# A change to a kernel

A Trainium2 kernel in raw Bass. Each change is traced through the code before it is run; then its result is given, and at the end why.

## The inputs

From the reference program:

~~~python
kernel_name = 'mk_flamingo_gated_d1_seqx_r2_0164e8'
~~~

The reference program's inputs, by name, type and shape:

~~~text
x: float32 [4, 2048, 512]
ctx_768: float32 [4, 77, 384]
g_xattn: float32 [1]
g_ffn: float32 [1]
L0_xattn_Wq: float32 [512, 1024]
L0_xattn_Wk: float32 [384, 1024]
L0_xattn_Wv: float32 [384, 1024]
L0_xattn_Wo: float32 [1024, 512]
L0_xattn_bo: float32 [512]
L0_ffn_W: float32 [8, 512, 512]
L0_ffn_b: float32 [8, 512]
L0_ffn_logits: float32 [8]
L0_ffn_u: float32 [8]
~~~

## The kernel

This version passes the check below. Parts that the changes do not touch are left out, as marked.

~~~python
from contextlib import ExitStack
import concourse.bass as bass
from concourse import mybir
ALU = mybir.AluOpType
ACT = mybir.ActivationFunctionType
AX = mybir.AxisListType
F32 = mybir.dt.float32
F16 = mybir.dt.float16
U32 = mybir.dt.uint32
P = 128
HEADS = 16
DH = 64
# ... lines 13 to 18 left out
def flamingo_layer(nc, x, ctx_in, g_xattn, g_ffn, wq, wk, wv, wo, bo, ffn_w, ffn_b, logits, u, out):
    B, SQ, D = x.shape
    _, J, CD = ctx_in.shape
    ID = HEADS * DH
    HJ = HEADS * J
    NOPS = ffn_w.shape[0]
    KT = D // P
    CT = CD // P
    HP = ID // P
    BJ = B * J
    NQ = SQ // P
    NC = -(-HJ // P)
    PW = 2 * J
    BODY = (NC - 1) * P
    TAIL = HJ - BODY
    TH = TAIL // 2
    LOW = NC * P
    KEYS = 2 * NC * P
    assert TAIL % 2 == 0 and TAIL + TH <= P
    assert (HP - 1) * PW + J > BODY >= (HP - 1) * PW and BODY + TH >= HJ - J
    HB = 512 // J
    BANKS = [(h, min(h + HB, HEADS)) for h in range(0, HEADS, HB)]
    NT = B * NQ
    FIRST = 6
    LOOPS = (NT - 3 - FIRST) // B
    assert B == 4 and D == 512 and len(BANKS) == 3
    with ExitStack() as stack:
        def sb(name, shape, dt=F32):
            return stack.enter_context(nc.sbuf_tensor(name, shape, dt))
        def sem(name):
            return stack.enter_context(nc.semaphore(name))
        class Carve:
            def __init__(self, base):
                self.base, self.at = base, 0
            def take(self, words):
                self.at += words
                return self.base[:, self.at - words:self.at]
        A_WORDS = KT * B * HJ
        SLOT_WORDS = B * KEYS // 2
        fold_area = sb("fold_area", [P, KT * SLOT_WORDS])
        a_split = fold_area[:, 0:A_WORDS].bitcast(F16).rearrange("p (k s b n) -> p k s b n", s=2, k=KT, b=B)
        slots = fold_area[:, :].bitcast(F16).rearrange("p (t b n) -> p t b n", t=KT, b=B)
        wf_raw = fold_area[:, (KT - 1) * SLOT_WORDS:(KT - 1) * SLOT_WORDS + KT * D].rearrange("p (k n) -> p k n", k=KT)
        vw_area = sb("vw_area", [P, KT * SLOT_WORDS])
        vw = vw_area[:, :].bitcast(F16).rearrange("p (t b c n) -> p t b c n", t=KT, b=B, n=P)
        c = Carve(vw_area)
        wv_raw = c.take(CT * ID).rearrange("p (k n) -> p k n", k=CT)
        ctx_raw = c.take(B * CD)[0:J, :].rearrange("p (b n) -> p b n", b=B)
        assert c.at <= SLOT_WORDS
        c.at = 2 * SLOT_WORDS
        wk_raw = c.take(CT * ID).rearrange("p (k n) -> p k n", k=CT)
        ctxT = c.take(CT * BJ).rearrange("p (k n) -> p k n", k=CT)
        assert c.at <= 3 * SLOT_WORDS
        c.at = 3 * SLOT_WORDS
        wq_raw = c.take(KT * ID).rearrange("p (k n) -> p k n", k=KT)
        assert c.at <= 4 * SLOT_WORDS
        early = sb("early", [P, HP * D + HP * BJ])
        c = Carve(early)
        wo_raw = c.take(HP * D).rearrange("p (h n) -> p h n", h=HP)
        vT = c.take(HP * BJ).rearrange("p (h n) -> p h n", h=HP)
        c = Carve(early)
        xin = c.take(2 * D).rearrange("p (r n) -> p r n", r=2)
        xn = c.take(D)
        xs = c.take(D).bitcast(F16).rearrange("p (s n) -> p s n", s=2)
        xT = c.take(2 * D).bitcast(F16).rearrange("p (r s k n) -> p r s k n", r=2, s=2, k=KT)
# ... lines 84 to 93 stand in the diff
        x2T = c.take(D).bitcast(F16).rearrange("p (s k n) -> p s k n", s=2, k=KT)
        outb = c.take(2 * D).rearrange("p (r n) -> p r n", r=2)
        probs = c.take(HJ)
        ps = c.take(KEYS // 2).bitcast(F16)
        pT = c.take(KEYS // 2).bitcast(F16).rearrange("p (c n) -> p c n", n=P)
        assert c.at <= HP * D + HP * BJ
        pT_last = fold_area[:, 0:KEYS // 2].bitcast(F16).rearrange("p (c n) -> p c n", n=P)
        wf_split = sb("wf_split", [P, KT * D])[:, :].bitcast(F16).rearrange("p (s k n) -> p s k n", s=2, k=KT)
        ident = sb("ident", [P, P])
        pick_area = sb("pick_area", [P, 88])
        pick, pick_idx = pick_area[0:1, 0:80], pick_area[0:1, 80:88].bitcast(U32)
# ... lines 105 to 107 left out
        VV, WO, KK, WQ, WF = range(5)
# ... lines 109 to 123 left out
        banks = stack.enter_context(nc.psum_tensor("banks", [P, 8, 512], F32))
        s_ps = [banks[:, 0:3, :], banks[:, 5:8, :]]
        o_ps, f_ps = banks[:, 3, :], banks[:, 4, :]
        ctx_loaded, wf_loaded, small_loaded, gates_loaded, bias_loaded = (
            sem("ctx_loaded"), sem("wf_loaded"), sem("small_loaded"), sem("gates_loaded"), sem("bias_loaded"))
        wv_loaded, wo_loaded, wq_loaded, wk_loaded = ([sem(f"{w}_loaded{n}") for n in range(2)] for w in ("wv", "wo", "wq", "wk"))
        ident_zero, ident_ready, floor_set, consts_set, pads_set = (
            sem("ident_zero"), sem("ident_ready"), sem("floor_set"), sem("consts_set"), sem("pads_set"))
        ctxT_done, ctxT_copied = sem("ctxT_done"), sem("ctxT_copied")
        v_done, v_copied, v_scaled, v_scaled_end = sem("v_done"), sem("v_copied"), sem("v_scaled"), sem("v_scaled_end")
        k_done, k_copied = sem("k_done"), sem("k_copied")
        parts_ready, amax_ready, amax_spread, pow_step = (
            [sem(f"{w}{m}") for m in range(5)] for w in ("parts_ready", "amax_ready", "amax_spread", "pow_step"))
        scale_v_ready, scale_q_ready, scale_f_ready = sem("scale_v_ready"), sem("scale_q_ready"), sem("scale_f_ready")
        wqT_done, wqT_even, wqT_odd = sem("wqT_done"), sem("wqT_even"), sem("wqT_odd")
# ... lines 139 to 144 stand in the diff
            sem("exp_scale_ready"), sem("o_scale_ready"), sem("f_scale_ready"), sem("bias_ready"))
        x_loaded = [sem(f"x_loaded{r}") for r in range(2)]
        turn_due = sem("turn_due")
        out_stored = [sem(f"out_stored{r}") for r in range(2)]
        x_stats, x_var, ve1_ready, x_rstd, xn_ready, res_ready = (
            sem("x_stats"), sem("x_var"), sem("ve1_ready"), sem("x_rstd"), sem("xn_ready"), sem("res_ready"))
        x_hi, x_lo, xT_turned = sem("x_hi"), sem("x_lo"), sem("xT_turned")
        s_done, mx_ready, shifted, exp_done = sem("s_done"), sem("mx_ready"), sem("shifted"), sem("exp_done")
        sum_ready, rsum_ready, p_ready, p_hi, p_lo, pT_turned, pad_zeroed = (
            sem("sum_ready"), sem("rsum_ready"), sem("p_ready"), sem("p_hi"), sem("p_lo"), sem("pT_turned"), sem("pad_zeroed"))
        p_tail, pT_parts = sem("p_tail"), [sem(f"pT_part{i}") for i in range(3)]
        o_done, x2_ready, x2_stats, x2_var, ve2_ready, x2_rstd, x2n_ready, x2b_ready = (
            sem("o_done"), sem("x2_ready"), sem("x2_stats"), sem("x2_var"), sem("ve2_ready"), sem("x2_rstd"), sem("x2n_ready"), sem("x2b_ready"))
        x2_hi, x2_lo, x2T_turned, f_done, out_ready = (
            sem("x2_hi"), sem("x2_lo"), sem("x2T_turned"), sem("f_done"), sem("out_ready"))
        block = stack.enter_context(nc.Block())
        def tile(q, b, lag):
            return q + (b + lag) // B, (b + lag) % B
        def valid(q):
            return not isinstance(q, int) or 0 <= q < NQ
        def nth(q, b, per=1):
            return q * (B * per) + b * per
        def positive(q, b, back):
            return not isinstance(q, int) or q * B + b - back >= 0
        def is_last(q, b):
            return isinstance(q, int) and q * B + b == NT - 1
# ... lines 171 to 182 left out
        def x2_place(q, b):
            return xT[:, 0] if is_last(q, b) else x2T
        def steps(eng, step):
            for n in range(FIRST):
                step(*tile(0, 0, n))
            with eng.Fori(FIRST // B, FIRST // B + LOOPS) as q:
                for n in range(B):
                    step(*tile(q, FIRST % B, n))
            for n in range(FIRST + LOOPS * B, NT + 3):
                step(*tile(0, 0, n))
        UNITS = KT * HP
# ... lines 194 to 206 stand in the diff
            return banks[:, first + e, 0:BJ].rearrange("p (b j) -> p b j", b=B)[:, :, start:stop]
        LAST_LOWS = [(0, 0, BODY - (HP - 1) * PW, LOW), (0, BODY - (HP - 1) * PW, J, TAIL),
                     (1, 0, BODY + TH - (HJ - J), TAIL), (1, BODY + TH - (HJ - J), J, LOW + TAIL - TH)]
        def low(lo, value, scale, hi):
            return nc.vector.scalar_tensor_tensor(out=lo, in0=value, scalar=scale, in1=hi, op0=ALU.mult, op1=ALU.subtract)
        @block.sync
        def _(sp):
            sp.dma_start(ctx_raw, ctx_in.rearrange("b j d -> j b d")).then_inc(ctx_loaded, 16)
            sp.dma_start(pick[0:1, 0:NOPS], logits.rearrange("(a n) -> a n", a=1)).then_inc(small_loaded, 16)
            sp.dma_start(pick[0:1, 8:8 + NOPS], u.rearrange("(a n) -> a n", a=1)).then_inc(small_loaded, 16)
            for n in range(2):
                cols = slice(n * ID // 2, (n + 1) * ID // 2)
                sp.dma_start(wv_raw[:, :, cols], wv.rearrange("(k p) n -> p k n", p=P)[:, :, cols]).then_inc(wv_loaded[n], 16)
            for n in range(2):
                rows = slice(n * HP // 2, (n + 1) * HP // 2)
                sp.dma_start(wo_raw[:, rows, :], wo.rearrange("(h p) n -> p h n", p=P)[:, rows, :]).then_inc(wo_loaded[n], 16)
            for n in range(2):
                cols = slice(n * ID // 2, (n + 1) * ID // 2)
                sp.dma_start(wk_raw[:, :, cols], wk.rearrange("(k p) n -> p k n", p=P)[:, :, cols]).then_inc(wk_loaded[n], 16)
            sp.wait_ge(idx_ready, 1)
            op = sp.value_load(pick_idx[0:1, 0:1], min_val=0, max_val=NOPS - 1)
            sp.dma_start(wf_raw, ffn_w[bass.ds(op, 1), :, :].rearrange("o (k p) n -> p (o k) n", p=P)).then_inc(wf_loaded, 16)
            for n in range(2):
                rows = slice(n * KT // 2, (n + 1) * KT // 2)
                sp.dma_start(wq_raw[:, rows, :], wq.rearrange("(k p) n -> p k n", p=P)[:, rows, :]).then_inc(wq_loaded[n], 16)
            def due(semaphore, count):
                sp.wait_ge(semaphore, count)
                sp.sem_inc(turn_due, 1)
            def turn_x(q1, b1):
                due(x_lo, nth(q1, b1) + 1)
                if positive(q1, b1, 2):
                    due(s_done, nth(q1, b1, len(BANKS)) - len(BANKS))
                sp.dma_start_transpose(xT[:, b1 % 2].rearrange("p s k n -> p (s k) n"),
                                       xs.rearrange("p s n -> p (s n)")).then_inc(xT_turned, 16)
            def load_x(ql, bl):
                sp.wait_ge(res_ready, nth(ql, bl) - 1)
                sp.dma_start(xin[:, bl % 2, :], x[bl, bass.ds(ql * P, P), :]).then_inc(x_loaded[bl % 2], 16)
# ... lines 244 to 250 stand in the diff
                if t == 2:
                    sp.wait_ge(k_done, HP)
                if t == 3:
                    sp.wait_ge(wqT_done, HP)
                    sp.wait_ge(parts_ready[WQ], 2)
                for b in range(B):
# ... lines 257 to 267 stand in the diff
                q2, b2 = tile(q, b, -2)
                q3, b3 = tile(q, b, -3)
                ql, bl = tile(q, b, 3)
                def store():
                    sp.wait_ge(out_ready, nth(q3, b3) + 1)
                    sp.dma_start(out[b3, bass.ds(q3 * P, P), :], outb[:, b3 % 2, :]).then_inc(out_stored[b3 % 2], 16)
                if valid(q3) and valid(q):
                    store()
                if valid(q2):
                    if positive(q2, b2, 1) and not is_last(q2, b2):
                        due(f_done, nth(q2, b2))
                    due(x2_lo, nth(q2, b2) + 1)
                    turned = x2_place(q2, b2)
                    sp.dma_start_transpose(turned.rearrange("p s k n -> p (s k) n"),
# ... lines 282 to 284 left out
                if valid(q1) and not is_first(q, b):
                    turn_x(q1, b1)
# ... lines 287 to 290 left out
                if valid(q):
                    *early, last = pieces(q, b)
                    turned = probs_place(q, b)
                    if not positive(q, b, 1):
                        sp.wait_ge(pad_zeroed, 1)
                    elif not early:
                        due(o_done, nth(q, b))
                    for piece in early:
                        for s, half_ready in enumerate((p_hi, p_lo)):
                            due(half_ready, pieces_done(q, b, piece))
                            sp.dma_start_transpose(turned[:, s * NC:s * NC + EARLY, :],
                                                   ps[:, s * LOW:s * LOW + EARLY * P]).then_inc(pT_parts[s], 16)
                    due(p_tail, nth(q, b) + 1)
                    if early:
                        sp.dma_start_transpose(turned[:, EARLY:NC, :], ps[:, EARLY * P:LOW]).then_inc(pT_parts[2], 16)
                    due(p_lo, pieces_done(q, b, last))
                    start = NC + EARLY if early else 0
                    sp.dma_start_transpose(turned[:, start:, :], ps[:, start * P:]).then_inc(pT_turned, 16)
            steps(sp, step)
            for r in range(2):
                sp.wait_ge(out_stored[r], 16 * (NT // 2))
        @block.gpsimd
        def _(pool):
# ... lines 314 to 322 left out
            pool.wait_ge(consts_set, 2)
            def x_scale(q1, b1):
                pool.wait_ge(x_var, nth(q1, b1) + 1)
                nc.gpsimd.tensor_tensor(ve1, mv1[:, 1:2], eps, ALU.add).then_inc(ve1_ready, 1)
                pool.wait_ge(ve1_ready, nth(q1, b1) + 1)
                nc.gpsimd.tensor_tensor(rstd1, ve1, neg_half, ALU.pow).then_inc(x_rstd, 1)
            def residual(q1, b1):
                if positive(q1, b1, 4):
                    pool.wait_ge(out_ready, nth(q1, b1) - 3)
                nc.gpsimd.tensor_tensor(res[:, b1, :], xin[:, b1 % 2, :], bias[:, 0, :], ALU.add).then_inc(res_ready, 1)
            def pads(first, end):
# ... lines 334 to 357 stand in the diff
                q1, b1 = tile(q, b, 1)
                q2, b2 = tile(q, b, -2)
                if valid(q2):
                    pool.wait_ge(x2_var, nth(q2, b2) + 1)
                    nc.gpsimd.tensor_tensor(ve2, mv2[:, 1:2], eps, ALU.add).then_inc(ve2_ready, 1)
                    pool.wait_ge(ve2_ready, nth(q2, b2) + 1)
                    nc.gpsimd.tensor_tensor(rstd2, ve2, neg_half, ALU.pow).then_inc(x2_rstd, 1)
                if valid(q1):
                    if not isinstance(q, int) or nth(q1, b1) > 1:
                        x_scale(q1, b1)
                    residual(q1, b1)
                if valid(q2):
                    pool.wait_ge(x2n_ready, nth(q2, b2) + 1)
                    nc.gpsimd.tensor_tensor(res[:, b2, :], res[:, b2, :], bias[:, 1, :], ALU.add).then_inc(x2b_ready, 1)
            steps(pool, step)
        @block.scalar
        def _(act):
            for b in range(B):
                act.wait_ge(ctxT_done, b + 1)
                nc.scalar.copy(ctxT[:, :, b * J:(b + 1) * J],
                               banks[:, b, 0:CT * J].rearrange("p (k n) -> p k n", k=CT)).then_inc(ctxT_copied, 1)
# ... lines 379 to 392 left out
                nc.scalar.activation(xs[:, 0, :], xn, ACT.Copy, scale=2.0 ** XN_BITS).then_inc(x_hi, 1)
            for h in range(0, HP, 2):
                act.wait_ge(v_done, h + 2)
                nc.scalar.copy(vT[:, h:h + 2, :], banks[:, h:h + 2, 0:BJ]).then_inc(v_copied, 1)
            def copy_k(h):
                act.wait_ge(k_done, h + 2)
                nc.scalar.copy(kT[:, h:h + 2, :], banks[:, k_bank(h):k_bank(h) + 2, 0:BJ]).then_inc(k_copied, 1)
            act.wait_ge(scale_v_ready, 1)
            act.wait_ge(v_copied, HP // 2)
            nc.scalar.activation(vT[:, 5:HP, :], vT[:, 5:HP, :], ACT.Copy, scale=scale_v).then_inc(v_scaled_end, 1)
            copy_k(0)
# ... lines 404 to 422 stand in the diff
            for h in range(0, HP, 2):
                act.wait_ge(wqT_done, h + 1)
                nc.scalar.activation(wqT[:, h, :], banks[:, WQ_BANKS[h], :], ACT.Copy, scale=scale_q).then_inc(wqT_even, 1)
            for k in range(KT):
                act.wait_ge(vw_turned[k], 16 * B)
# ... lines 428 to 434 stand in the diff
                        x_high(0, 1)
            act.wait_ge(exp_scale_ready, 1)
            def step(q, b):
                q1, b1 = tile(q, b, 1)
                q2, b2 = tile(q, b, -2)
                if valid(q2):
                    act.wait_ge(x2n_ready, nth(q2, b2) + 1)
                    if positive(q2, b2, 1):
                        act.wait_ge(x2T_turned, nth(q2, b2, 16))
                    nc.scalar.activation(x2s[:, 0, :], x2n, ACT.Copy, scale=2.0 ** XN_BITS).then_inc(x2_hi, 1)
                first = is_first(q, b)
# ... lines 446 to 449 left out
                if valid(q):
# ... lines 451 to 456 left out
                    nc.scalar.copy(ps.rearrange("p (s n) -> p s n", s=2)[:, :, HJ:HJ + TH],
                                   ps[:, BODY:HJ].rearrange("p (s n) -> p s n", s=2)).then_inc(p_tail, 1)
            NB = len(BANKS)
            def exponentials(q, b, k):
                cols = slice(BANKS[k][0] * J, BANKS[k][1] * J)
                act.wait_ge(shifted, nth(q, b, NB) + k + 1)
                nc.scalar.activation(probs[:, cols], probs[:, cols], ACT.Exp, scale=exp_scale).then_inc(exp_done, 1)
# ... lines 464 to 477 left out
        def _(dve):
# ... lines 479 to 482 left out
            nc.vector.tensor_scalar(shifted_logits, draw_logits, pick[0:1, 34:35], None, ALU.subtract).then_inc(pick_step, 1)
            dve.wait_ge(pick_step, 6)
            nc.vector.tensor_scalar(pick[0:1, 56:64], shifted_logits, pick[0:1, 33:34], None, ALU.subtract).then_inc(pick_step, 1)
            dve.wait_ge(pick_step, 7)
            nc.vector.tensor_tensor(pick[0:1, 64:72], pick[0:1, 56:64], pick[0:1, 48:56], ALU.subtract).then_inc(pick_step, 1)
# ... lines 488 to 491 left out
            def part(m, n, data):
                return nc.vector.tensor_reduce(part_of(m, n), data, AX.XY, ALU.max, apply_absolute_value=True).then_inc(parts_ready[m], 1)
            def largest(m):
                dve.wait_ge(parts_ready[m], PARTS[m])
                nc.vector.reduce_max(amax[:, m:m + 1], parts_of(m), AX.X).then_inc(amax_ready[m], 1)
            def power_of_two(m, bank):
                dve.wait_ge(amax_spread[m], 1)
                nc.vector.reduce_max(top[:, m:m + 1], banks[:, bank, 0:P], AX.X).then_inc(pow_step[m], 1)
                dve.wait_ge(pow_step[m], 1)
                nc.vector.tensor_scalar(pow2[:, m:m + 1].bitcast(U32), top[:, m:m + 1].bitcast(U32), 0x7F800000, None,
                                        ALU.bitwise_and).then_inc(pow_step[m], 1)
                dve.wait_ge(pow_step[m], 2)
                nc.vector.reciprocal(rcp[:, m:m + 1], pow2[:, m:m + 1]).then_inc(pow_step[m], 1)
            def x_moments(q1, b1):
                dve.wait_ge(x_loaded[b1 % 2], (q1 * 2 + b1 // 2 + 1) * 16)
                nc.vector.bn_stats(bn1, xin[:, b1 % 2, :]).then_inc(x_stats, 1)
            def x_variance():
                nc.vector.bn_aggr(mv1, bn1).then_inc(x_var, 1)
            def x_normalized(q1, b1):
                dve.wait_ge(x_rstd, nth(q1, b1) + 1)
                nc.vector.tensor_scalar(xn, xin[:, b1 % 2, :], mv1[:, 0:1], rstd1, ALU.subtract, ALU.mult).then_inc(xn_ready, 1)
            def x_low(q1, b1):
# ... lines 514 to 521 stand in the diff
            dve.wait_ge(floor_set, 1)
            value_part(0)
            for n in range(2):
                dve.wait_ge(wo_loaded[n], 16)
                part(WO, n, wo_raw[:, n * HP // 2:(n + 1) * HP // 2, :])
            largest(WO)
            value_part(1)
# ... lines 529 to 536 stand in the diff
                                           op0=ALU.mult, op1=ALU.mult).then_inc(scale_v_ready, 1)
# ... lines 538 to 550 stand in the diff
                                            pair_of_heads(slots[:, t, :, cols]), ALU.subtract).then_inc(vwT_lo, 1)
                else:
                    for e, start, stop, beyond in LAST_LOWS:
                        key = (HEADS - 2 + e) * J
                        nc.vector.tensor_tensor(slots[:, t, :, key + beyond + start:key + beyond + stop], one_bank(first, e, start, stop),
                                                slots[:, t, :, key + start:key + stop], ALU.subtract).then_inc(vwT_lo, 1)
# ... lines 557 to 568 stand in the diff
                        dve.wait_ge(pow_step[KK], 3)
                        dve.wait_ge(pow_step[WQ], 3)
# ... lines 571 to 586 stand in the diff
            for k in range(KT):
                dve.wait_ge(vw_turned[k], 16 * B)
# ... lines 589 to 597 stand in the diff
                        dve.wait_ge(x_stats, 1)
                        x_variance()
                    if v == 4:
                        x_normalized(0, 0)
                    if v == 6:
                        x_low(0, 0)
                    if v == 8:
                        x_moments(0, 1)
                    if v == 9:
                        dve.wait_ge(x_stats, 2)
                        x_variance()
# ... lines 609 to 613 left out
            nc.vector.scalar_tensor_tensor(out=exp_scale, in0=pow2[:, KK:KK + 1], scalar=back * 2.0 ** -XN_BITS * DH ** -0.5,
                                           in1=pow2[:, WQ:WQ + 1], op0=ALU.mult, op1=ALU.mult).then_inc(exp_scale_ready, 1)
            nc.vector.scalar_tensor_tensor(out=back_o, in0=pow2[:, VV:VV + 1], scalar=back * 2.0 ** -PROB_BITS,
                                           in1=pow2[:, WO:WO + 1], op0=ALU.mult, op1=ALU.mult).then_inc(o_scale_ready, 1)
            dve.wait_ge(gate_ready, 1)
            nc.vector.scalar_tensor_tensor(out=f_scale, in0=pow2[:, WF:WF + 1], scalar=2.0 ** (-WF_BITS - XN_BITS),
# ... lines 620 to 625 left out
            def step(q, b):
# ... lines 627 to 634 left out
                def shift(k):
                    h0, h1 = BANKS[k]
                    dve.wait_ge(mx_ready, nth(q, b, NB) + k + 1)
                    nc.vector.tensor_tensor(by_head(probs[:, h0 * J:h1 * J]), by_head(s_ps[b % 2][:, k, 0:(h1 - h0) * J]),
                                            mx[:, h0:h1].unsqueeze(2).to_broadcast([P, h1 - h0, J]), ALU.subtract).then_inc(shifted, 1)
# ... lines 640 to 650 left out
                def probs_low(piece):
                    h0, h1 = heads_of(piece)
                    dve.wait_ge(p_hi, pieces_done(q, b, piece))
                    low(ps[:, LOW + h0 * J:LOW + h1 * J], probs[:, h0 * J:h1 * J], 2.0 ** PROB_BITS,
                        ps[:, h0 * J:h1 * J]).then_inc(p_lo, 1)
                def output():
# ... lines 657 to 662 left out
                    nc.vector.scalar_tensor_tensor(out=outb[:, b3 % 2, :], in0=f_ps, scalar=f_scale, in1=res[:, b3, :],
                                                   op0=ALU.mult, op1=ALU.add).then_inc(out_ready, 1)
                def attention_sum():
# ... lines 666 to 669 left out
                    nc.vector.scalar_tensor_tensor(out=res[:, bp, :], in0=o_ps, scalar=o_scale, in1=res[:, bp, :],
                                                   op0=ALU.mult, op1=ALU.add).then_inc(x2_ready, 1)
                    dve.wait_ge(x2_ready, nth(qp, bp) + 1)
                    nc.vector.bn_stats(bn2, res[:, bp, :]).then_inc(x2_stats, 1)
# ... lines 674 to 690 left out
                if valid(q2):
                    dve.wait_ge(x2_rstd, nth(q2, b2) + 1)
                    nc.vector.tensor_scalar(x2n, res[:, b2, :], mv2[:, 0:1], rstd2, ALU.subtract, ALU.mult).then_inc(x2n_ready, 1)
# ... lines 694 to 723 left out
        def _(pe):
            def split_products(ps, lhs, rhs, first, last):
                for n, (l, r) in enumerate(((0, 0), (0, 1), (1, 0))):
                    mm = nc.tensor.matmul(ps, lhs(l), rhs(r), start=first and n == 0, stop=last and n == 2)
                return mm
            pe.wait_ge(ident_ready, 1)
            pe.wait_ge(ctx_loaded, 16)
            for b in range(B):
                for k in range(CT):
                    mm = nc.tensor.transpose(banks[:, b, k * J:(k + 1) * J], ctx_raw[:, b, k * P:(k + 1) * P], ident[0:J, 0:J])
                mm.then_inc(ctxT_done, 1)
            pe.wait_ge(ctxT_copied, B)
            for h in range(HP):
                if h % (HP // 2) == 0:
                    pe.wait_ge(wv_loaded[h // (HP // 2)], 16)
                for k in range(CT):
                    mm = nc.tensor.matmul(banks[:, h, 0:BJ], wv_raw[:, k, h * P:(h + 1) * P], ctxT[:, k, :],
                                          start=k == 0, stop=k == CT - 1)
                mm.then_inc(v_done, 1)
# ... lines 743 to 770 stand in the diff
                    nc.tensor.matmul(banks[:, first + e, 0:BJ], weights[rows, h, t * P:(t + 1) * P], data[rows, h, :],
                                     start=True, stop=True).then_inc(done, 1)
            for t in range(KT):
# ... lines 774 to 780 stand in the diff
                    if u == 1:
                        pe.wait_ge(pow_step[WO], 1)
                    if u == 2:
                        pe.wait_ge(v_scaled, 2)
                        pe.wait_ge(k_copied, 1)
# ... lines 786 to 798 stand in the diff
                            spread(KK, 6)
                            spread(WQ, 7)
                        if h == 5:
                            pe.wait_ge(pow_step[KK], 1)
                            for n in range(2):
                                pe.wait_ge(wq_loaded[n], 16)
                            query_turned(0)
                        if h == 6:
# ... lines 807 to 813 stand in the diff
                    v = k * HP + h
                    if v < 4:
# ... lines 816 to 830 stand in the diff
                    mm.then_inc(s_done, 1)
            def attention(q, b):
                *early, last = pieces(q, b)
                turned = probs_place(q, b)
                turns = 16 if not positive(q, b, 1) else 32
                if early:
                    for s in range(2):
                        pe.wait_ge(pT_parts[s], turns)
                else:
                    pe.wait_ge(pT_turned, nth(q, b, 16) + 16)
# ... lines 841 to 847 stand in the diff
                    if early and ch == EARLY:
                        pe.wait_ge(pT_parts[2], turns)
                        pe.wait_ge(pT_turned, nth(q, b, 16) + 16)
                    split_products(o_ps, lambda s: turned[:, s * NC + ch, :], lambda s: vw[:, :, b, s * NC + ch, :], ch == 0, False)
                for ch in (NC - 1, 2 * NC - 1):
                    mm = nc.tensor.matmul(o_ps, turned[0:TAIL + TH, ch, :], vw[0:TAIL + TH, :, b, ch, :],
                                          start=False, stop=ch == 2 * NC - 1)
                mm.then_inc(o_done, 1)
            def ffn(q, b):
                pe.wait_ge(x2T_turned, nth(q, b, 16) + 16)
                if positive(q, b, 1):
# ... lines 859 to 864 left out
                for k in range(KT):
                    mm = split_products(f_ps, lambda s: turned[:, s, k, :], lambda s: wf_split[:, s, k, :], k == 0, k == KT - 1)
                mm.then_inc(f_done, 1)
# ... lines 868 to 895 left out
~~~

## The check

Each version is built for the chip and then run in the instruction-level simulator with its race detector on. The run must end, and the outputs must be finite and agree with the reference within bounds. A version can fail by a data race, a semaphore race, a deadlock, NaN or inf, wrong values, a read of memory that it has not written, or a refusal by the build. The simulator fills memory that was never written with NaN and refuses most reads of bytes that still belong to an earlier tile.

## Change 1, to the kernel above

~~~diff
--- before.py
+++ after.py
@@ -84,10 +84,13 @@
         res = c.take(4 * D).rearrange("p (r n) -> p r n", r=4)
         bias = c.take(2 * D).rearrange("p (k n) -> p k n", k=2)
         assert c.at <= HP * D + HP * BJ
+        k_stage = res[:, 2:4, :].rearrange("p r n -> p (r n)")[:, 0:2 * BJ].rearrange("p (e n) -> p e n", e=2)
         late = sb("late", [P, HP * D + HP * BJ])
         c = Carve(late)
         kT = c.take(HP * BJ).rearrange("p (h n) -> p h n", h=HP)
         wqT = c.take(HP * D).rearrange("p (h n) -> p h n", h=HP)
+        c.at = HP * BJ
+        v_stage = c.take(4 * BJ).rearrange("p (r e n) -> p r e n", r=2, e=2)
         c = Carve(late)
         x2n = c.take(D)
         x2s = c.take(D).bitcast(F16).rearrange("p (s n) -> p s n", s=2)
@@ -139,6 +142,8 @@
         wf_scaled, wf_hi, wf_lo = sem("wf_scaled"), sem("wf_hi"), sem("wf_lo")
         a_done, a_hi, a_lo = sem("a_done"), sem("a_hi"), sem("a_lo")
         vwT_done, vwT_hi, vwT_tail, vwT_lo = sem("vwT_done"), sem("vwT_hi"), sem("vwT_tail"), sem("vwT_lo")
+        v_staged, v_stage_hi, v_stage_lo = sem("v_staged"), sem("v_stage_hi"), sem("v_stage_lo")
+        k_staged, k_stage_hi, k_stage_lo = sem("k_staged"), sem("k_stage_hi"), sem("k_stage_lo")
         vw_turned = [sem(f"vw_turned{t}") for t in range(KT)]
         pick_step, idx_ready, gate_ready = sem("pick_step"), sem("idx_ready"), sem("gate_ready")
         exp_scale_ready, o_scale_ready, f_scale_ready, bias_ready = (
@@ -194,13 +199,22 @@
         V_BANKS = [0, 4, 2]
         A_BANKS = [6, 2, 0, 4]
         WQ_BANKS = [6, 7, 2, 3, 0, 1, 4, 5]
-        LOWS = [*range(HP), HP + 3]
+        LOWS = 4
+        STAGED_EACH = 5
         def k_bank(h):
             return 2 + h if h < 2 else 6 + h % 2
+        def staged(u):
+            return u % STAGED_EACH == STAGED_EACH - 1
+        def staged_before(u):
+            return u // STAGED_EACH
+        def highs_after(u):
+            return u + 1 - staged_before(u + 1)
         def lows_after(u):
-            return u // HP * LOWS[HP] + LOWS[u % HP + 1]
+            return highs_after(u) + (u + 1) // HP * (LOWS - 1)
         def pair_banks(first):
             return banks[:, first:first + 2, 0:BJ].rearrange("p e (b j) -> p e b j", b=B)
+        def pair_of_stage(stage):
+            return stage.rearrange("p e (b j) -> p e b j", b=B)
         def pair_of_heads(cols):
             return cols.rearrange("p b (e j) -> p e b j", e=2)
         def one_bank(first, e, start, stop):
@@ -244,7 +258,8 @@
             def turn_values(t):
                 sp.wait_ge(pads_set, 1 if t < KT - 1 else 2)
                 sp.wait_ge(vwT_tail, t + 1)
-                sp.wait_ge(vwT_lo, (t + 1) * LOWS[HP])
+                sp.wait_ge(vwT_lo, lows_after((t + 1) * HP - 1))
+                sp.wait_ge(v_stage_lo, staged_before((t + 1) * HP))
                 if t == 0:
                     sp.wait_ge(v_done, HP)
                     sp.wait_ge(ctxT_done, B)
@@ -257,11 +272,11 @@
                     sp.dma_start_transpose(vw[:, t, b, :, :], slots[:, t, b, :]).then_inc(vw_turned[t], 16)
             for t in range(KT - 1):
                 turn_values(t)
-            turn_x(0, 0)
             sp.wait_ge(vwT_done, 2 * UNITS)
             sp.dma_start(bias[:, 0, :], bo.rearrange("(a n) -> a n", a=1).to_broadcast([P, D])).then_inc(bias_loaded, 16)
             sp.dma_start(bias[:, 1, :], ffn_b[bass.ds(op, 1), :].to_broadcast([P, D])).then_inc(bias_loaded, 16)
             turn_values(KT - 1)
+            turn_x(0, 0)
             turn_x(0, 1)
             def step(q, b):
                 q1, b1 = tile(q, b, 1)
@@ -334,24 +349,51 @@
                 return slots[:, first:end].rearrange("p t b (s n) -> p (t b s) n", s=2)[:, :, BODY + TAIL + TH:LOW]
             nc.gpsimd.memset(pads(0, KT - 1), 0.0).then_inc(pads_set, 1)
             wf_flat = wf_raw.rearrange("p k n -> p (k n)")
+            def staged_value(n):
+                t, h = divmod((n + 1) * STAGED_EACH - 1, HP)
+                value = pair_of_stage(v_stage[:, n % 2, :, :])
+                hi, lo = (pair_of_heads(slots[:, t, :, at + h * PW:at + (h + 1) * PW]) for at in (0, LOW))
+                pool.wait_ge(v_staged, n + 1)
+                nc.gpsimd.tensor_copy(hi, value).then_inc(v_stage_hi, 1)
+                pool.wait_ge(v_stage_hi, n + 1)
+                nc.gpsimd.tensor_tensor(lo, value, hi, ALU.subtract).then_inc(v_stage_lo, 1)
+            def staged_key(n):
+                k, h = divmod((n + 1) * STAGED_EACH - 1, HP)
+                value = pair_of_stage(k_stage)
+                hi, lo = (pair_of_heads(a_split[:, k, s, :, h * PW:(h + 1) * PW]) for s in range(2))
+                pool.wait_ge(vw_turned[k], 16 * B)
+                pool.wait_ge(k_staged, n + 1)
+                nc.gpsimd.tensor_copy(hi, value).then_inc(k_stage_hi, 1)
+                pool.wait_ge(k_stage_hi, n + 1)
+                nc.gpsimd.tensor_tensor(lo, value, hi, ALU.subtract).then_inc(k_stage_lo, 1)
+            staged_value(0)
             pool.wait_ge(scale_f_ready, 1)
             nc.gpsimd.tensor_tensor(wf_flat, wf_flat, scale_f.to_broadcast([P, KT * D]), ALU.mult).then_inc(wf_scaled, 1)
+            staged_value(1)
             pool.wait_ge(wf_scaled, 1)
             pool.wait_ge(wf_hi, 1)
             nc.gpsimd.tensor_tensor(wf_split[:, 1, :, :].rearrange("p k n -> p (k n)"), wf_flat,
                                     wf_split[:, 0, :, :].rearrange("p k n -> p (k n)"), ALU.subtract).then_inc(wf_lo, 1)
             pool.wait_ge(wf_lo, 1)
             nc.gpsimd.memset(pads(KT - 1, KT), 0.0).then_inc(pads_set, 1)
+            for n in range(2, staged_before(UNITS)):
+                staged_value(n)
+            staged_key(0)
             x_scale(0, 0)
+            staged_key(1)
             x_scale(0, 1)
+            staged_key(2)
             pool.wait_ge(bias_loaded, 32)
             pool.wait_ge(gate_ready, 1)
             for k in range(2):
                 nc.gpsimd.tensor_tensor(bias[:, k, :], bias[:, k, :], gates[:, k:k + 1].to_broadcast([P, D]), ALU.mult).then_inc(bias_ready, 1)
             pool.wait_ge(bias_ready, 2)
+            staged_key(3)
             pool.wait_ge(x_loaded[0], 16)
             residual(0, 0)
             pool.wait_ge(x_loaded[1], 16)
+            for n in range(4, staged_before(UNITS)):
+                staged_key(n)
             pool.wait_ge(a_done, 2 * UNITS)
             nc.gpsimd.memset(ps.rearrange("p (s n) -> p s n", s=2)[:, :, BODY + TAIL + TH:LOW], 0.0).then_inc(pad_zeroed, 1)
             def step(q, b):
@@ -404,19 +446,25 @@
             def value_high(t, h):
                 u = t * HP + h
                 act.wait_ge(vwT_done, 2 * (u + 1))
-                nc.scalar.copy(pair_of_heads(slots[:, t, :, h * PW:(h + 1) * PW]), pair_banks(V_BANKS[u % 3])).then_inc(vwT_hi, 1)
+                if staged(u):
+                    n = staged_before(u)
+                    if n >= 2:
+                        act.wait_ge(v_stage_lo, n - 1)
+                    nc.scalar.copy(v_stage[:, n % 2, :, :], banks[:, V_BANKS[u % 3]:V_BANKS[u % 3] + 2, 0:BJ]).then_inc(v_staged, 1)
+                else:
+                    nc.scalar.copy(pair_of_heads(slots[:, t, :, h * PW:(h + 1) * PW]), pair_banks(V_BANKS[u % 3])).then_inc(vwT_hi, 1)
             for t in range(KT):
                 if t == KT - 1:
                     act.wait_ge(wf_lo, 1)
                 for h in range(HP):
                     value_high(t, h)
-                act.wait_ge(vwT_hi, (t + 1) * HP)
+                    if t < KT - 1 and h == 3:
+                        copy_k(2 * t + 2)
+                    if (t, h) == (1, 4):
+                        act.wait_ge(wf_scaled, 1)
+                        nc.scalar.copy(wf_split[:, 0, :, :], wf_raw).then_inc(wf_hi, 1)
+                act.wait_ge(vwT_hi, highs_after((t + 1) * HP - 1))
                 nc.scalar.copy(slots[:, t, :, LOW + BODY:LOW + BODY + TAIL], slots[:, t, :, BODY:HJ]).then_inc(vwT_tail, 1)
-                if t < KT - 1:
-                    copy_k(2 * t + 2)
-                if t == 0:
-                    act.wait_ge(wf_scaled, 1)
-                    nc.scalar.copy(wf_split[:, 0, :, :], wf_raw).then_inc(wf_hi, 1)
             for r in range(2):
                 act.dma_start(xin[:, r, :], x[r, 0:P, :]).then_inc(x_loaded[r], 16)
             act.wait_ge(scale_q_ready, 1)
@@ -428,7 +476,13 @@
                 for h in range(HP):
                     v = k * HP + h
                     act.wait_ge(a_done, 2 * (v + 1))
-                    nc.scalar.copy(pair_of_heads(a_split[:, k, 0, :, h * PW:(h + 1) * PW]), pair_banks(A_BANKS[v % 4])).then_inc(a_hi, 1)
+                    if staged(v):
+                        n = staged_before(v)
+                        if n:
+                            act.wait_ge(k_stage_lo, n)
+                        nc.scalar.copy(k_stage, banks[:, A_BANKS[v % 4]:A_BANKS[v % 4] + 2, 0:BJ]).then_inc(k_staged, 1)
+                    else:
+                        nc.scalar.copy(pair_of_heads(a_split[:, k, 0, :, h * PW:(h + 1) * PW]), pair_banks(A_BANKS[v % 4])).then_inc(a_hi, 1)
                     if v == 5:
                         x_high(0, 0)
                     if v == 22:
@@ -514,8 +568,8 @@
                 dve.wait_ge(x_hi, nth(q1, b1) + 1)
                 low(xs[:, 1, :], xn, 2.0 ** XN_BITS, xs[:, 0, :]).then_inc(x_lo, 1)
             def value_part(n):
-                dve.wait_ge(v_copied, n + 1)
-                part(VV, n, vT[:, 2 * n:2 * n + 2, :])
+                dve.wait_ge(v_done, 2 * n + 2)
+                part(VV, n, banks[:, 2 * n:2 * n + 2, 0:BJ])
             def key_part(n):
                 dve.wait_ge(k_copied, n + 1)
                 part(KK, n, kT[:, 2 * n:2 * n + 2, :])
@@ -529,8 +583,8 @@
             value_part(2)
             value_part(3)
             largest(VV)
-            power_of_two(WO, 4)
-            power_of_two(VV, 0)
+            power_of_two(WO, 0)
+            power_of_two(VV, 4)
             dve.wait_ge(pow_step[WO], 3)
             dve.wait_ge(pow_step[VV], 3)
             nc.vector.scalar_tensor_tensor(out=scale_v, in0=rcp[:, VV:VV + 1], scalar=2.0 ** FOLD_BITS, in1=rcp[:, WO:WO + 1],
@@ -538,13 +592,12 @@
             dve.wait_ge(scale_v_ready, 1)
             for h0, h1 in ((0, 2), (2, 5)):
                 nc.vector.tensor_scalar(vT[:, h0:h1, :], vT[:, h0:h1, :], scale_v, None, ALU.mult).then_inc(v_scaled, 1)
-            dve.wait_ge(wf_loaded, 16)
-            part(WF, 0, wf_raw)
-            largest(WF)
             def value_low(t, h):
                 u = t * HP + h
+                if staged(u):
+                    return
                 first = V_BANKS[u % 3]
-                dve.wait_ge(vwT_hi, u + 1)
+                dve.wait_ge(vwT_hi, highs_after(u))
                 if h < HP - 1:
                     cols = slice(h * PW, (h + 1) * PW)
                     nc.vector.tensor_tensor(pair_of_heads(slots[:, t, :, LOW + h * PW:LOW + (h + 1) * PW]), pair_banks(first),
@@ -557,12 +610,24 @@
             for t in range(KT):
                 for h in range(HP):
                     value_low(t, h)
-                    if (t, h) == (0, 1):
+                    if (t, h) == (0, 2):
+                        dve.wait_ge(wf_loaded, 16)
+                        part(WF, 0, wf_raw)
+                        largest(WF)
+                    if (t, h) == (0, 3):
+                        key_part(0)
+                    if (t, h) == (0, 6):
                         power_of_two(WF, 7)
                         dve.wait_ge(pow_step[WF], 3)
                         nc.vector.tensor_scalar(scale_f, rcp[:, WF:WF + 1], 2.0 ** WF_BITS, None, ALU.mult).then_inc(scale_f_ready, 1)
-                    if (t, h) == (0, 3):
-                        key_part(0)
+                    if 0 < t < KT - 1 and h == 3:
+                        dve.wait_ge(wq_loaded[t - 1], 16)
+                        part(WQ, t - 1, wq_raw[:, (t - 1) * KT // 2:t * KT // 2, :])
+                    if t < KT - 1 and h == 6:
+                        key_part(t + 1)
+                    if (t, h) == (2, 6):
+                        largest(WQ)
+                        largest(KK)
                     if (t, h) == (KT - 1, 3):
                         power_of_two(KK, 6)
                         power_of_two(WQ, 7)
@@ -571,16 +636,6 @@
                         nc.vector.scalar_tensor_tensor(out=scale_q, in0=rcp[:, KK:KK + 1], scalar=2.0 ** FOLD_BITS, in1=rcp[:, WQ:WQ + 1],
                                                        op0=ALU.mult, op1=ALU.mult).then_inc(scale_q_ready, 1)
                         dve.wait_ge(scale_q_ready, 1)
-                    if t == 1 and h in (2, 5):
-                        n = h // 3
-                        dve.wait_ge(wq_loaded[n], 16)
-                        part(WQ, n, wq_raw[:, n * KT // 2:(n + 1) * KT // 2, :])
-                if t < KT - 1:
-                    key_part(t + 1)
-                if t == 1:
-                    largest(WQ)
-                if t == 2:
-                    largest(KK)
             for h in range(1, HP, 2):
                 dve.wait_ge(wqT_done, h + 1)
                 nc.vector.tensor_scalar(wqT[:, h, :], banks[:, WQ_BANKS[h], :], scale_q, None, ALU.mult).then_inc(wqT_odd, 1)
@@ -589,9 +644,10 @@
                 for h in range(HP):
                     v = k * HP + h
                     cols = slice(h * PW, (h + 1) * PW)
-                    dve.wait_ge(a_hi, v + 1)
-                    nc.vector.tensor_tensor(pair_of_heads(a_split[:, k, 1, :, cols]), pair_banks(A_BANKS[v % 4]),
-                                            pair_of_heads(a_split[:, k, 0, :, cols]), ALU.subtract).then_inc(a_lo, 1)
+                    if not staged(v):
+                        dve.wait_ge(a_hi, highs_after(v))
+                        nc.vector.tensor_tensor(pair_of_heads(a_split[:, k, 1, :, cols]), pair_banks(A_BANKS[v % 4]),
+                                                pair_of_heads(a_split[:, k, 0, :, cols]), ALU.subtract).then_inc(a_lo, 1)
                     if v == 1:
                         x_moments(0, 0)
                     if v == 2:
@@ -743,28 +799,37 @@
             def spread(m, bank):
                 pe.wait_ge(amax_ready[m], 1)
                 nc.tensor.transpose(banks[:, bank, 0:P], amax[:, m:m + 1].to_broadcast([P, P]), ident[:, :]).then_inc(amax_spread[m], 1)
-            def key_piece(h, k):
-                if k == 0 and h % (HP // 2) == 0:
+            def keys_of(h):
+                if h % (HP // 2) == 0:
                     pe.wait_ge(wk_loaded[h // (HP // 2)], 16)
-                if k == 0 and h == 2:
+                if h == 2:
                     pe.wait_ge(v_copied, HP // 2)
-                if k == 0 and h >= 4:
+                if h >= 4 and h % 2 == 0:
                     pe.wait_ge(k_copied, h // 2)
-                mm = nc.tensor.matmul(banks[:, k_bank(h), 0:BJ], wk_raw[:, k, h * P:(h + 1) * P], ctxT[:, k, :],
-                                      start=k == 0, stop=k == CT - 1)
-                if k == CT - 1:
-                    mm.then_inc(k_done, 1)
-            pe.wait_ge(v_copied, 3)
-            spread(WO, 4)
-            for k in range(CT):
-                key_piece(0, k)
-            spread(VV, 0)
-            for k in range(CT):
-                key_piece(1, k)
+                for k in range(CT):
+                    mm = nc.tensor.matmul(banks[:, k_bank(h), 0:BJ], wk_raw[:, k, h * P:(h + 1) * P], ctxT[:, k, :],
+                                          start=k == 0, stop=k == CT - 1)
+                mm.then_inc(k_done, 1)
+            pe.wait_ge(v_copied, 2)
+            spread(WO, 0)
+            pe.wait_ge(parts_ready[VV], 2)
+            keys_of(0)
+            spread(VV, 4)
+            keys_of(1)
             def query_turned(h):
                 for k in range(KT):
                     mm = nc.tensor.transpose(banks[:, WQ_BANKS[h], k * P:(k + 1) * P], wq_raw[:, k, h * P:(h + 1) * P], ident[:, :])
                 mm.then_inc(wqT_done, 1)
+            def value_bank_free(u):
+                if staged(u):
+                    pe.wait_ge(v_staged, staged_before(u) + 1)
+                else:
+                    pe.wait_ge(vwT_lo, lows_after(u))
+            def key_bank_free(v):
+                if staged(v):
+                    pe.wait_ge(k_staged, staged_before(v) + 1)
+                else:
+                    pe.wait_ge(a_lo, highs_after(v))
             def unit(first, weights, data, t, h, done):
                 for e in range(2):
                     rows = slice(DH * e, DH * e + DH)
@@ -774,7 +839,7 @@
                 for h in range(HP):
                     u = t * HP + h
                     if u >= 3:
-                        pe.wait_ge(vwT_lo, lows_after(u - 3))
+                        value_bank_free(u - 3)
                     if u == 0:
                         pe.wait_ge(v_scaled, 1)
                         pe.wait_ge(pow_step[VV], 1)
@@ -786,13 +851,14 @@
                     if u == 5:
                         pe.wait_ge(v_scaled_end, 1)
                     unit(V_BANKS[u % 3], wo_raw, vT, t, h, vwT_done)
-                    if u == 0:
-                        pe.wait_ge(v_copied, HP // 2)
+                    if t < KT - 1 and h == 3:
+                        for hk in (2 + 2 * t, 3 + 2 * t):
+                            keys_of(hk)
+                    if (t, h) == (0, 5):
+                        pe.wait_ge(k_copied, 2)
                         spread(WF, 7)
-                    if u == 1:
+                    if (t, h) == (1, 0):
                         pe.wait_ge(pow_step[WF], 1)
-                    if t < KT - 1 and h % 4:
-                        key_piece(2 + 2 * t + h // 4, h % 4 - 1)
                     if t == KT - 1:
                         if h == 3:
                             pe.wait_ge(k_copied, HP // 2)
@@ -807,7 +873,7 @@
                             pe.wait_ge(pow_step[WQ], 1)
                             query_turned(1)
             for h in range(2, HP):
-                pe.wait_ge(vwT_lo, lows_after(UNITS - 4 + h // 2))
+                value_bank_free(UNITS - 4 + h // 2)
                 query_turned(h)
             for k in range(KT):
                 for h in range(HP):
@@ -816,15 +882,18 @@
                         pe.wait_ge(wqT_even, v + 1)
                         pe.wait_ge(wqT_odd, v + 1)
                     else:
-                        pe.wait_ge(a_lo, v - 3)
+                        key_bank_free(v - 4)
                     unit(A_BANKS[v % 4], wqT, kT, k, h, a_done)
+            def keys_folded():
+                pe.wait_ge(a_lo, highs_after(UNITS - 1))
+                pe.wait_ge(k_stage_lo, staged_before(UNITS))
             def scores(q, b):
                 pe.wait_ge(xT_turned, nth(q, b, 16) + 16)
                 for n, (h0, h1) in enumerate(BANKS):
                     if positive(q, b, 2):
                         pe.wait_ge(shifted, nth(q, b, len(BANKS)) + n + 1 - 2 * len(BANKS))
                     else:
-                        pe.wait_ge(a_lo, UNITS)
+                        keys_folded()
                     for k in range(KT):
                         mm = split_products(s_ps[b % 2][:, n, 0:(h1 - h0) * J], lambda s: xT[:, b % 2, s, k, :],
                                             lambda s: a_split[:, k, s, b, h0 * J:h1 * J], k == 0, k == KT - 1)
@@ -841,7 +910,7 @@
                 if positive(q, b, 1):
                     pe.wait_ge(x2_ready, nth(q, b))
                 else:
-                    pe.wait_ge(a_lo, UNITS)
+                    keys_folded()
                     for t in range(KT):
                         pe.wait_ge(vw_turned[t], 16 * B)
                 for ch in range(NC - 1):
~~~

### Trace

1. Hunks, in order.
- `k_stage` is carved from `res[:, 2:4]` (early area). `v_stage` is carved from the late area at `c.at = HP * BJ`.
- Six semaphores are added.
- `LOWS`, `staged`, `highs_after` and `lows_after` change the counts; every fifth unit is staged.
- SP: `turn_values` waits on `v_stage_lo` too, and `turn_x(0, 0)` moves behind the last `turn_values`.
- Pool: `staged_value` and `staged_key` split the staged units.
- ACT: staged units are copied to `v_stage` or `k_stage`; `copy_k` and the wf copy move into the h loop.
- DVE: `value_part` reads `banks` instead of `vT`; the WO and VV spread banks swap; the WF, WQ and KK parts move; staged units are skipped.
- PE: `keys_of`, the bank-free helpers and `keys_folded`; spreads move.

2. Sizes. B=4, KT=4, HP=8, UNITS=32. The asserts with three banks leave J=69 or 77, so BJ is 276 or 308. `k_stage` needs 2*BJ = 552 or 616 words of 1024. `v_stage` needs 4*BJ = 1104 or 1232 words inside an area of 4096+8*BJ. Both fit.

3. Staged units are u = 4, 9, 14, 19, 24, 29, at (t,h) = (0,4), (1,1), (1,6), (2,3), (3,0), (3,5). None has h=7, so the four-way `LAST_LOWS` split and the ACT tail copy of `BODY:HJ` (BODY >= 14J) never touch a staged pair. `lows_after(31)` = 26 + 4*3 = 38. DVE issues 22 single lows and 4*4 for h=7, which is 38. `highs_after(31)` is 26, the number of unstaged ACT copies. The counts agree.

4. Does `value_part` still own its source? It had `dve.wait_ge(v_copied, n + 1)` and now has `dve.wait_ge(v_done, 2 * n + 2)` followed by `part(VV, n, banks[:, 2 * n:2 * n + 2, 0:BJ])`. ACT has, for h=0, `act.wait_ge(v_done, h + 2)` and `nc.scalar.copy(vT[:, h:h + 2, :], banks[:, h:h + 2, 0:BJ])`. For n=0 and h=0 both engines wait for v_done >= 2 and then read banks 0 and 1 on all 128 partitions. For n=1 both wait for 4 and read banks 2 and 3. No semaphore stands between the two reads of any pair. The Trainium skill's PSUM page says that ScalarE reading with VectorE reading the same bank and quadrant raises `PSUM_COLLISION`, and that colliding readers get wrong data. The removed `v_copied` wait was what kept DVE off these banks. This is an unordered bank conflict.

5. Spread banks. `spread(WO, 0)` waits `v_copied` 2, so ACT has finished banks 0 to 3, and amax_ready[WO], which DVE raises after `value_part(0)` in queue order. `spread(VV, 4)` writes bank 4 after amax_ready[VV], which follows all four parts on DVE and so v_done 8. ACT's copy of banks 4 and 5 is v_copied 3. Between the spreads PE runs `keys_of(0)`, whose k_bank is 2, and it waits only for wk_loaded. Neither supplies v_copied 3. The transpose into bank 4 is therefore not held behind ACT's third copy by any printed wait: `keys_of(2)`, the first to wait `v_copied` 4, comes later. The old `pe.wait_ge(v_copied, 3)` covered it. This is a second unordered access, improbable in timing.

6. When does `v_stage` die? `wqT = c.take(HP * D)` begins at `HP * BJ`, the very word where `v_stage` begins. Row 0 is words 0 to 2*BJ of wqT and row 1 the next 2*BJ. wqT[:, 0] covers words 0-511, wqT[:, 1] 512-1023, wqT[:, 2] 1024-1535. Pool reads row 0 last for n=4 (u=24) and row 1 last for n=5 (u=29), ending in v_stage_lo 5 and 6.

7. Which waits precede the wqT writes? On ACT at n=5, `act.wait_ge(v_stage_lo, n - 1)` asks for 4, that is n=3 done. After that come vwT_hi 26, scale_q_ready and `act.wait_ge(wqT_done, h + 1)`. wqT_done 1 comes from PE `query_turned(0)` at (3,5); PE's `value_bank_free` on a staged u waits `v_staged`, which ACT raises, not `v_stage_lo`. scale_q_ready comes from DVE at (3,3), which has no Pool wait after wf's scale. DVE's `wqT[:, 1, :]` waits wqT_done 2 only. SP alone waits for v_stage_lo 6, in `turn_values(3)`, and its vw_turned[3] is met by ACT and DVE only at k=3. So ACT's wqT[:, 0] can overwrite row 0 while Pool's n=4 subtraction reads it, and DVE's wqT[:, 1] can overwrite row 1 under n=5. Nothing orders these pairs: a write-after-read race.

8. `k_stage` against `vT`. It occupies early words 4096 onward, where `vT` begins. ACT writes it after a_done 10, and PE finishes its matmuls in program order, so all vT reads by value units are past. Reuse is held by `act.wait_ge(k_stage_lo, n)`. Pool's own `residual` into res[:, 2] follows staged_key(5) behind Pool's wait for `ve1_ready` 3 in `x_scale(0, 2)`, which a Pool instruction after staged_key(5) raises. That place closes.

9. `staged_value` in slot 3 aliases wf_raw. n=4 and 5 run on Pool after wf_lo, whose source reads include ACT's copy through `wf_hi`. This closes too.

10. Deadlock over Pool's new order? `staged_key(0)` needs ACT v=4, then `x_scale(0, 0)` needs DVE's x_var at v=2, and `x_normalized(0, 0)` at DVE v=4 needs only that x_scale. ACT v=9 waits k_stage_lo 1, already given. `x_scale(0, 1)` follows staged_key(1) and needs DVE v=9, which needs a_hi of v=8. `turn_x(0, 0)` now waits behind `turn_values(3)`, which needs v_stage_lo 6, pads_set 2 and wqT_done 8, none of them behind turn_x. No cycle appears.

11. Operands. Pool touches only SBUF (`v_stage`, `k_stage`, `slots`, `a_split`), and ACT's and DVE's PSUM reads are legal forms.

12. Weighing. The first fault met is the pair of DVE and ACT reads of banks 0 and 1 right after v_done 2, released by the same event. Later the wqT writes race with Pool's last `v_stage` reads, and `spread(VV, 4)` lacks its v_copied 3. All belong to one class. The expected failure is a data race, the PSUM bank conflict included, before any value is compared.

Verdict before the run: it fails with a data race (chance of passing: 7 in 100).

### Result

The version failed with a data race.

~~~text
PsumBankConflict: PSUM bank conflict (core 0): Activation READ(banks) and the earlier DVE READ(banks) both use PSUM bank 0, partitions 0-31, and nothing orders them: the earlier instruction is DVE instruction #7 and engine Activation is only synchronized with DVE instructions through #2.
Prior Instruction I-1426 : DVE TensorReduce wait:S[v_done]>=2 out=[dt.float32@red_set:[[64, 128], [1, 1]]] in=[dt.float32@banks_set:[[4096, 128], [512, 2], [1, 308]]] op=AluOpType.max axis=AxisListType.XY apply_absolute_value=True  update:S[parts_ready0]++1
Current Instruction I-880 : ACT TensorCopy wait:S[v_done]>=2 out=[dt.float32@early_set+4096:[[6560, 128], [1, 616]]] in=[dt.float32@banks_set:[[4096, 128], [512, 2], [1, 308]]]  update:S[v_copied]++1
Prior Instruction Traceback:
  File
~~~

## Trying a fix

Step 4 found it: DVE instruction #7 is I-1426, `value_part(0)`; I-880 is ACT's first `v_copied` copy; the traceback is cut. A repair must put `v_copied` before DVE's reads, which also closes step 5 through `amax_ready[VV]`; step 7 needs `v_stage_lo` waits on ACT and DVE.

~~~diff
--- before.py
+++ after.py
@@ -469,4 +469,5 @@
                 act.dma_start(xin[:, r, :], x[r, 0:P, :]).then_inc(x_loaded[r], 16)
             act.wait_ge(scale_q_ready, 1)
+            act.wait_ge(v_stage_lo, staged_before(UNITS))
             for h in range(0, HP, 2):
                 act.wait_ge(wqT_done, h + 1)
@@ -569,5 +570,5 @@
                 low(xs[:, 1, :], xn, 2.0 ** XN_BITS, xs[:, 0, :]).then_inc(x_lo, 1)
             def value_part(n):
-                dve.wait_ge(v_done, 2 * n + 2)
+                dve.wait_ge(v_copied, n + 1)
                 part(VV, n, banks[:, 2 * n:2 * n + 2, 0:BJ])
             def key_part(n):
@@ -637,4 +638,5 @@
                                                        op0=ALU.mult, op1=ALU.mult).then_inc(scale_q_ready, 1)
                         dve.wait_ge(scale_q_ready, 1)
+            dve.wait_ge(v_stage_lo, staged_before(UNITS))
             for h in range(1, HP, 2):
                 dve.wait_ge(wqT_done, h + 1)
~~~

Each DVE read of a bank pair now follows ACT's copy, so `amax_ready[VV]` carries all four copies to `spread(VV, 4)`, and DVE's in-place scaling of `vT` is ordered too. Pool's six subtractions finish before `wqT` is written. They need only earlier ACT and DVE work, so the new waits close no cycle. The remaining risk is a hidden fault in Pool's staging, in reuse of `k_stage`, or in left-out lines. Chance of passing: 80 in 100.

The patched version passed the check.

The run confirms that the patched version passes; it was not run on a chip. No run tested the first and third hunks, the `v_stage_lo` waits, apart from the second, which removes the reported conflict, so the run does not prove that they are needed. The patch cures the fault and gives up the overlap of each DVE maximum with ACT's copy of the same two banks. "A repair must" is too strong: ACT waiting for `parts_ready[VV]` would separate the reads. "Step 7 needs" waits on ACT and DVE is too strong as well: PE waiting for `v_stage_lo` 6 before `query_turned(0)` would order the writes to `wqT` through `wqT_done`. "Only earlier ACT and DVE work" omits PE's `vwT_done`, Pool's `wf_lo` and a DMA.

## Why change 1 failed

The deciding rule is in the Trainium skill's PSUM page: ScalarE and VectorE may not access one bank and quadrant at once, two reads included. Before the change DVE read `vT` in SBUF after ACT's copy, so it never read a bank beside ACT there. On a chip, reads that overlap raise `PSUM_COLLISION` and return mostly wrong data.

The trace in hindsight. The trace's verdict was right, and step 4 decided it. One clause there is false: "what kept DVE off these banks" was not the removed wait but the operand, since `value_part` read `vT` in SBUF. The wait ordered that read after the copy.

The first run stopped before the faults of steps 5 and 7 could show. In the patched version `amax_ready[VV]` follows `v_copied` 4, which orders `spread(VV, 4)` after ACT's third copy. ACT and DVE both wait for `v_stage_lo` 6 before their first write to `wqT`. `wqT[:, 0]` lies within row 0 of `v_stage`, which needs only a count of 5, so ACT's wait for 6 is stricter than that write needs; `wqT[:, 2]` reaches row 1 and needs 6.

The trace missed that DVE's in-place scaling of `vT[:, 2:5, :]` had lost its order after `v_copied` 3: PE's wait for `v_copied` 2 covers `vT[:, 0:4, :]`, not `vT[:, 4, :]`. The restored wait brings that order back; it was not run as a fault of its own.

To carry over. When a reduction is moved from an SBUF copy to the PSUM bank it was copied from, check that a semaphore orders it against the copying engine, since reads of one bank and quadrant by two different engines also collide when they overlap. Then look for later instructions that relied on the removed wait.
